# A change to a kernel

A Trainium2 kernel in Tile. Each change is traced through the code before it is run; then its result is given, and at the end why.

## The inputs

From the reference program:

~~~python
kernel_name = 'mk_conv_preact_d4_conv_nchw192_2e6538'
~~~

The reference program's inputs, by name, type and shape:

~~~text
x: float32 [32, 192, 56, 56]
L0_conv_Wqkv: float32 [192, 576]
L0_conv_bqkv: float32 [576]
L0_conv_proj_w: float32 [192, 192]
L0_conv_proj_b: float32 [192]
L0_conv_dwc_w: float32 [192, 1, 3, 3]
L0_conv_dwc_b: float32 [192]
L0_conv_an_bias: float32 [6, 49, 7, 7]
L0_conv_na_bias: float32 [6, 49, 7, 7]
L0_conv_ah_bias: float32 [1, 6, 49, 56, 1]
L0_conv_aw_bias: float32 [1, 6, 49, 1, 56]
L0_conv_ha_bias: float32 [1, 6, 56, 1, 49]
L0_conv_wa_bias: float32 [1, 6, 1, 56, 49]
L1_conv_Wk: float32 [192, 192]
L1_conv_Wv: float32 [192, 192]
L1_conv_Wr: float32 [192, 192]
L1_conv_Wo: float32 [192, 192]
L1_conv_ln_g: float32 [192]
L1_conv_ln_b: float32 [192]
L1_conv_w_decay: float32 [192]
L1_conv_u: float32 [192]
L2_conv_offset: float32 [48, 2]
L3_conv_z: float32 [1, 32, 55, 55]
L3_conv_W1: float32 [64, 32]
L3_conv_b1: float32 [64]
L3_conv_f1: float32 [1, 64, 1, 1]
L3_conv_W2: float32 [64, 64]
L3_conv_b2: float32 [64]
L3_conv_f2: float32 [1, 64, 1, 1]
L3_conv_W3: float32 [192, 64]
L3_conv_deltas: float32 [1, 192, 1, 1]
L3_conv_shift: float32 [1, 192, 1, 1]
L3_conv_bias: float32 [1, 192, 1, 1]
L3_conv_distance_map: float32 [1, 1, 55, 55]
~~~

## The kernel

This version passes the check below. Parts that the changes do not touch are left out, as marked.

~~~python
import math
from contextlib import ExitStack
import numpy as np
import concourse.bass as bass
import concourse.tile as tile
from concourse import mybir
from concourse._compat import with_exitstack
F32 = mybir.dt.float32
I32 = mybir.dt.int32
AF = mybir.ActivationFunctionType
ALU = mybir.AluOpType
AX = mybir.AxisListType
# ... lines 13 to 16 left out
S = 56
# ... lines 18 to 28 left out
POOL = 7
PAIR = 2 * AG
HA = HEADS * AG
GROUP = C // 32
GN_EPS = 1e-5
LN_EPS = 1e-5
KRON = POOL * POOL
WIDTHS = (16, 16, 16, 8)
# ... lines 37 to 41 left out
KH = KS // 2
PERIOD = 83
NF = PERIOD // 2 + 1
BANK = 512
def _resize_matrix():
    at = (np.arange(S) + 0.5) * POOL / S - 0.5
    w = np.maximum(0.0, 1.0 - np.abs(at[:, None] - np.arange(POOL)[None, :]))
    return w / w.sum(1, keepdims=True)
def _constants():
# ... lines 51 to 62 left out
    same = np.kron(np.eye(C // GROUP), np.ones((GROUP, GROUP))) / GROUP
    two = [same[:, 0:128], np.concatenate([same[:, 128:C], same[:, 128:C]], 1)]
    norm4 = np.zeros((128, 2, 2, 128))
    for t in range(2):
        norm4[:, 0, t] = two[t][0:128]
        norm4[0:64, 1, t] = norm4[64:128, 1, t] = 0.5 * two[t][128:C]
# ... lines 69 to 71 left out
    return {
        "spread": spread,
        "norm4": norm4.reshape(128, 4, 128),
# ... lines 75 to 80 left out
        "mean": np.full((T, T), 1.0 / C),
# ... lines 82 to 84 left out
def _spectral_constants():
# ... lines 86 to 97 left out
    back = 2 * np.pi / PERIOD * np.outer(u, p + KH)
    cos, sin = np.cos(back), np.sin(back)
# ... lines 100 to 107 left out
    same = np.arange(2 * R)[:, None] // R == np.arange(2 * R)[None, :] // R
# ... lines 109 to 129 left out
class _Norm:
    def __init__(self, nc, pool, psum, group, tag):
        self.nc, self.pool, self.psum, self.group, self.tag = nc, pool, psum, group, tag
    def tile(self, name, shape):
        return self.pool.tile(shape, F32, name=name, tag=f"gn_{name}", bufs=2)
    def __call__(self, st):
        nc = self.nc
        mv = self.tile("mv", [T, 2, 2])
        for t in range(2):
            nc.vector.bn_aggr(mv[:, t, :], st[:, t].rearrange("p a b -> p (a b)"))
        ps = self.psum.tile([T, BANK], F32, name="gn_ps", tag=self.tag)
        nc.tensor.matmul(ps[:, 0:2], self.group, mv[:, :, 0], start=True, stop=True)
        mean = self.tile("mean", [T, 2])
        nc.vector.tensor_copy(mean, ps[:, 0:2])
        d = self.tile("d", [T, 2])
        nc.vector.tensor_tensor(d, mv[:, :, 0], mean, ALU.subtract)
        nc.vector.tensor_tensor(d, d, d, ALU.mult)
        nc.vector.tensor_tensor(d, d, mv[:, :, 1], ALU.add)
        ps2 = self.psum.tile([T, BANK], F32, name="gn_ps2", tag=self.tag)
        nc.tensor.matmul(ps2[:, 0:2], self.group, d, start=True, stop=True)
        rs = self.tile("rs", [T, 2])
        nc.vector.tensor_scalar(rs, ps2[:, 0:2], GN_EPS, None, ALU.add)
        nc.scalar.activation(rs, rs, AF.Ln)
        nc.scalar.activation(rs, rs, AF.Exp, scale=-0.5)
        nb = self.tile("nb", [T, 2])
        nc.vector.scalar_tensor_tensor(nb, mean, -1.0, rs, ALU.mult, ALU.mult)
        return mean, rs, nb
@with_exitstack
def make_filter(ctx: ExitStack, tc: tile.TileContext, a, consts, filt, spectra):
    nc = tc.nc
    cp = ctx.enter_context(tc.tile_pool(name="f_c", bufs=1))
    wp = ctx.enter_context(tc.tile_pool(name="f_w", bufs=2))
# ... lines 162 to 194 left out
    def sine(ps, b, f):
# ... lines 196 to 200 left out
        nc.vector.tensor_scalar(m, m, BIG, None, ALU.subtract)
# ... lines 202 to 221 left out
    for t in range(2):
        decay = wp.tile([T, P2], F32, name="decay", tag="decay")
        nc.scalar.activation(decay, dist, AF.Exp, scale=nd[:, t : t + 1])
# ... lines 225 to 234 left out
    NI, PR = 16, 2 * (S + 1)
# ... lines 236 to 240 left out
    def psum():
        return pp.tile([128, BANK], F32, name="ps", tag="ps")
    for c0 in range(0, C, 2 * NI):
# ... lines 244 to 250 left out
        _rows_to_spectra(nc, psum, t, f1, y, NI // 2)
        g = wp.tile([84, 2 * NI, 2, 42], F32, name="g", tag="g")
        for i0, m in _batches(NI):
            for i in range(2):
                ps = psum()
# ... lines 256 to 263 left out
def attention(ctx: ExitStack, tc: tile.TileContext, a, k, x1):
# ... lines 265 to 267 left out
    xp = ctx.enter_context(tc.tile_pool(name="a_x", bufs=2))
    wp = ctx.enter_context(tc.tile_pool(name="a_w", bufs=2))
    sp = ctx.enter_context(tc.tile_pool(name="a_s", bufs=2))
    pp = ctx.enter_context(tc.tile_pool(name="a_p", bufs=4, space=PSUM))
    mm = nc.tensor.matmul
# ... lines 273 to 275 left out
    def psum():
        return pp.tile([128, 2, BANK], F32, name="ps", tag="ps")
# ... lines 278 to 280 left out
            nc.sync.dma_start(out=to(t), in_=ap)
        return t
    def all_of(t):
        return t
    pairs = _Pairs(nc, cp)
    qkv, qkvb = a["L0_conv_Wqkv"], a["L0_conv_bqkv"]
    def taking(name, col):
        return (
            const(f"{name}_a", [128, C], (all_of, qkv[0:128, col : col + C])),
            const(
                f"{name}_c",
                [65, C],
                (lambda t: t[0:64], qkv[128:C, col : col + C]),
                (lambda t: t[64:65], qkvb[col : col + C].unsqueeze(0)),
            ),
        )
    def giving(name, row):
        w = a["L0_conv_WqkvT"]
        return (
            const(f"{name}_a", [128, C + 1], (all_of, w[row : row + 128])),
            const(f"{name}_c", [64, C + 1], (all_of, w[row + 128 : row + C])),
        )
    wq, wv = taking("wq", 0), taking("wv", 2 * C)
    wqT, wkT = giving("wqT", 0), giving("wkT", C)
    proj = pairs.blocks("proj", a["L0_conv_proj_w"])
    pb, dwb = pairs.vector("pb", a["L0_conv_proj_b"]), pairs.vector("dwb", a["L0_conv_dwc_b"])
    dw = a["L0_conv_dwc_w"].rearrange("p o h w -> p (o h w)")
    dww = const(
        "dww",
        [128, 2, 9],
        (lambda t: t[:, 0, :], dw[0:128]),
        (lambda t: t[UP, 1, :], dw[128:C]),
        (lambda t: t[LOW, 1, :], dw[128:C]),
    )
    ident = const("ident", [128, 128], (all_of, k["ident"]))
    norm4 = const("norm4", [128, 4, 128], (all_of, k["norm4"]))
    heads = const("heads", [PAIR, 2 * HD], (all_of, k["heads"]))
    NK = len(WIDTHS)
    xs_a = [cp.tile([128, S * w], F32, name=f"xs_a{j}", tag=f"xs_a{j}") for j, w in enumerate(WIDTHS)]
    xs_c = [cp.tile([128, S * w], F32, name=f"xs_c{j}", tag=f"xs_c{j}") for j, w in enumerate(WIDTHS)]
    for j, w in enumerate(WIDTHS):
        nc.sync.dma_start(out=xs_c[j][64:KC], in_=k["spread"][:, S * STARTS[j] : S * (STARTS[j] + w)])
    def coefficients(name, grid, cols, rows):
        t = cp.tile([128, 2 * NK, HA], F32, name=name, tag=name)
        nc.gpsimd.memset(t, 0.0)
        g = grid.rearrange("(y x) c -> y x c", x=POOL)
        for j, w in enumerate(WIDTHS):
            for h in range(2):
                y0, x0 = 3 * h, GRID[j]
                nc.sync.dma_start(out=t[65:93, 2 * j + h], in_=rows[28 * h : 28 * h + 28])
                nc.sync.dma_start(out=t[93 : 93 + w, 2 * j + h], in_=cols[STARTS[j] : STARTS[j] + w])
                for y in range(4):
                    nc.sync.dma_start(out=t[109 + 4 * y : 113 + 4 * y, 2 * j + h], in_=g[y0 + y, x0 : x0 + 4])
        return t
    gk_c = coefficients("gk_c", a["anT"], a["awT"], a["ahT"])
    gq_c = coefficients("gq_c", a["naT"], a["waT"], a["haT"])
    agents_b = [
        (
            cp.tile([128, 4 * AG], F32, name=f"ag_a{i}", tag=f"ag_a{i}"),
            cp.tile([64, 2 * AG], F32, name=f"ag_c{i}", tag=f"ag_c{i}"),
        )
        for i in range(2)
    ]
    v_a = cp.tile([128, S + 2, S + 2], F32, name="v_a", tag="v_a")
    v_c = cp.tile([128, S // 2 + 2, S + 2], F32, name="v_c", tag="v_c")
    for t in (*agents_b[0], *agents_b[1], v_a, v_c):
        nc.gpsimd.memset(t, 0.0)
    def small(name, shape):
        return sp.tile(shape, F32, name=name, tag=name)
    def by_half(t):
        return t.rearrange("p (h y) x -> p h y x", h=2)
    def sizes(j):
        w = WIDTHS[j]
        return w, 28 * w, 28 * w // SUB
    def block(ps, j):
        w, n, _ = sizes(j)
        return ps[:, :, :n].rearrange("p h (y x) -> p h y x", x=w)
    def load(b):
        x = xp.tile([128, S, S], F32, name="x_a", tag="x_a"), xp.tile([128, S // 2, S], F32, name="x_c", tag="x_c")
        nc.sync.dma_start(out=x[0], in_=a["x"][b, 0:128])
# ... lines 361 to 367 stand in the diff
            nc.vector.bn_stats(st_a[:, i], flat[0][:, i * 448 : (i + 1) * 448])
        for i in range(4):
            nc.vector.bn_stats(st_c[:, i], flat[1][:, i * 392 : (i + 1) * 392])
# ... lines 371 to 399 stand in the diff
        fours = small("fours", [64, 2 * POOL, POOL])
        for h, r in HALVES:
            nc.vector.tensor_reduce(
                fours[:, h * POOL : (h + 1) * POOL], by_x[1][r].rearrange("p (w y) q -> p w q y", y=4), AX.X, ALU.add
            )
        nc.vector.tensor_tensor(
# ... lines 406 to 414 stand in the diff
        for i, cols in enumerate((slice(0, 128), slice(128, C))):
            n = (128, 64)[i]
            for s in range(2):
                mm(ps[:n, i, :AG], wq[s][:, cols], pools[s], start=(s == 0), stop=(s == 1))
        for h in range(HEADS):
            t, i = divmod(h, 4)
            r = slice(i * HD, (i + 1) * HD)
            nc.scalar.mul(ag[t][r, i * AG : (i + 1) * AG], ps[r, t, :AG], HD**-0.5)
        return ag
    def seen(ag, w, to_c, name):
        ps = psum()
        for i, cols in enumerate((slice(0, 128), slice(128, C + 1))):
            n = (128, 65)[i]
            mm(ps[:n, i, : 4 * AG], w[0][:, cols], ag[0], start=True, stop=True)
            mm(ps[:n, i, 4 * AG : HA], w[1][:, cols], ag[1], start=True, stop=True)
        g = small(name, [128, HA])
        nc.scalar.copy(g, ps[:, 0, :HA])
        nc.scalar.copy(to_c[0:65], ps[0:65, 1, :HA].unsqueeze(1).to_broadcast([65, 2 * NK, HA]))
        return g
    def normed(x, rs, nb, j):
        w, n, _ = sizes(j)
        cols = slice(STARTS[j], STARTS[j] + w)
        nc.scalar.activation(
            xs_a[j].rearrange("p (y x) -> p y x", x=w), x[0][:, :, cols], AF.Identity, bias=nb[:, 0:1], scale=rs[:, 0:1]
        )
        for h, r in HALVES:
            nc.scalar.activation(
                xs_c[j][0:64, h * n : (h + 1) * n].rearrange("p (y x) -> p y x", x=w),
                x[1][r, :, cols],
                AF.Identity,
                bias=nb[r, 1:2],
                scale=rs[r, 1:2],
            )
    def find_v(j):
        w, n, _ = sizes(j)
        cols = slice(1 + STARTS[j], 1 + STARTS[j] + w)
        half = [slice(h * n, (h + 1) * n) for h in range(2)]
        ps = psum()
        for h in range(2):
            mm(ps[:, h, :n], wv[0][:, 0:128], xs_a[j][:, half[h]], start=True, stop=False)
            mm(ps[:, h, :n], wv[1][:, 0:128], xs_c[j][0:65, half[h]], start=False, stop=True)
        nc.scalar.copy(by_half(v_a[:, 1 : S + 1, cols]), block(ps, j))
        flat = wp.tile([128, 3, CH], F32, name="v", tag="v", bufs=2)
        nc.scalar.copy(flat[:, 0:2, :n], ps[:, :, :n])
        ps = psum()
        for h, r in HALVES:
            mm(ps[r, 0, :n], wv[0][:, 128:C], xs_a[j][:, half[h]], start=True, stop=False)
        for h, r in HALVES:
            mm(ps[r, 0, :n], wv[1][:, 128:C], xs_c[j][0:65, half[h]], start=False, stop=True)
        nc.scalar.copy(v_c[:, 1:29, cols], ps[:, 0, :n].rearrange("p (y x) -> p y x", x=w))
        nc.scalar.copy(flat[:, 2, :n], ps[:, 0, :n])
        nc.scalar.copy(v_c[UP, 29, cols], ps[LOW, 0, 0:w])
        nc.scalar.copy(v_c[LOW, 0, cols], ps[UP, 0, n - w : n])
        return flat
    def convolve(j):
        w, n, _ = sizes(j)
        o = []
        for t, (v, rows) in enumerate(((v_a, S), (v_c, S // 2))):
            dst = wp.tile([128, rows, w], F32, name="o", tag=f"o{t}{j}", bufs=1)
            def tap(i):
                y, x = i // 3, STARTS[j] + i % 3
                return v[:, y : y + rows, x : x + w]
            nc.scalar.activation(dst, tap(4), AF.Identity, bias=dwb[:, t : t + 1], scale=dww[:, t, 4:5])
            for i in (0, 1, 2, 3, 5, 6, 7, 8):
                nc.vector.scalar_tensor_tensor(dst, tap(i), dww[:, t, i : i + 1], dst, ALU.mult, ALU.add)
            o.append(dst.rearrange("p y x -> p (y x)"))
        return o
    def weigh(j, g, low, sums):
        _, n, _ = sizes(j)
        prs = []
        for p in range(3):
            cols = slice(p * PAIR, (p + 1) * PAIR)
            ps = psum()
            for h in range(2):
                px = slice(h * n, (h + 1) * n)
                mm(ps[P2, h, :n], g[:, cols], xs_a[j][:, px], start=True, stop=False)
                mm(ps[P2, h, :n], gk_c[0:KC, 2 * j + h, cols], xs_c[j][0:KC, px], start=False, stop=True)
            nc.vector.tensor_reduce(low[:, j, p : p + 1], ps[P2, :, :n], AX.XY, ALU.max, negate=True)
            pr = wp.tile([PAIR, 2, CH], F32, name="pr", tag="weights", bufs=5)
            nc.scalar.activation(
                pr[:, :, :n], ps[P2, :, :n], AF.Exp, bias=low[:, j, p : p + 1], accum_out=sums[:, j, p : p + 1]
# ... lines 496 to 498 left out
    def turn(j, prs, v):
        _, _, ns = sizes(j)
        vT = wp.tile([SUB, 4, 3 * 128], F32, name="vT", tag="vT")
        for s0 in range(0, ns, 2):
            ps = psum()
# ... lines 504 to 508 left out
        prT = wp.tile([SUB, 8, HA], F32, name="prT", tag="turned", bufs=2)
        for q in range(0, 2 * ns, 2):
            ps = psum()
# ... lines 512 to 519 left out
    def gather(j, prT, vT, got):
        _, _, ns = sizes(j)
        ps = psum()
        for p in range(3):
            out = ps[P2, 0, p * 64 : (p + 1) * 64]
            for q in range(2 * ns):
                h, s = divmod(q, ns)
                c = h * 128 + p * 64 if p < 2 else 256 + h * 64
                mm(out, prT[:, q, p * PAIR : (p + 1) * PAIR], vT[:, s, c : c + 64], start=(q == 0), stop=(q == 2 * ns - 1))
        nc.vector.tensor_copy(got[:, j], ps[P2, 0, :C])
    def join(low, sums, got):
        m = small("m", [PAIR, 3])
        nc.vector.tensor_reduce(m, low.rearrange("p j a -> p a j"), AX.X, ALU.min)
        f = small("f", [PAIR, NK, 3])
        nc.vector.tensor_tensor(f, m.unsqueeze(1).to_broadcast([PAIR, NK, 3]), low, ALU.subtract)
        nc.scalar.activation(f, f, AF.Exp)
        nc.vector.tensor_tensor(sums, sums, f, ALU.mult)
        den = small("den", [PAIR, 3])
        nc.vector.tensor_reduce(den, sums.rearrange("p j a -> p a j"), AX.X, ALU.add)
        nc.vector.reciprocal(den, den)
        nc.vector.tensor_tensor(f, f, den.unsqueeze(1).to_broadcast([PAIR, NK, 3]), ALU.mult)
        by_pair = got.rearrange("p j (a d) -> p (j a) d", a=3)
        nc.vector.tensor_tensor(
            by_pair, by_pair, _bc(f.rearrange("p j a -> p (j a)"), [PAIR, NK * 3, 2 * HD]), ALU.mult
        )
        values = small("values", [PAIR, 3, 2 * HD])
        nc.vector.tensor_reduce(values.rearrange("p a d -> p (a d)"), got.rearrange("p j c -> p c j"), AX.X, ALU.add)
        nc.vector.tensor_tensor(values, values, heads.unsqueeze(1).to_broadcast([PAIR, 3, 2 * HD]), ALU.mult)
        return values
    def ask(j, g):
        _, _, ns = sizes(j)
        pq = wp.tile([SUB, 8, HA], F32, name="pq", tag="turned", bufs=2)
        for q0 in range(0, 2 * ns, 4):
            for q in range(q0, q0 + 4, 2):
                ps = psum()
                for i in range(2):
                    px = slice((q + i) * SUB, (q + i + 1) * SUB)
                    mm(ps[:SUB, i, :HA], xs_a[j][:, px], g, start=True, stop=False)
                    mm(ps[:SUB, i, :HA], xs_c[j][0:KC, px], gq_c[0:KC, 2 * j + (q + i) // ns], start=False, stop=True)
                by_head = ps[:SUB, :, :HA].rearrange("p i (h g) -> p i h g", g=AG)
                mx = sp.tile([SUB, 2, HEADS], F32, name="mx", tag="mx", bufs=4)
                nc.vector.tensor_reduce(mx, by_head, AX.X, ALU.max)
                nc.vector.tensor_tensor(
                    pq[:, q : q + 2].rearrange("p i (h g) -> p i h g", g=AG),
                    by_head,
                    _bc(mx, [SUB, 2, HEADS, AG]),
                    ALU.subtract,
                )
            flat = pq[:, q0 : q0 + 4].rearrange("p i c -> p (i c)")
            rows = flat.rearrange("p (r g) -> p r g", g=AG)
            nc.scalar.activation(flat, flat, AF.Exp)
            sm = sp.tile([SUB, 4 * HEADS], F32, name="sm", tag="sm", bufs=4)
            nc.vector.tensor_reduce(sm, rows, AX.X, ALU.add)
            nc.vector.reciprocal(sm, sm)
            nc.vector.tensor_tensor(rows, rows, _bc(sm, [SUB, 4 * HEADS, AG]), ALU.mult)
        return pq
    def turn_back(j, pq):
        _, n, ns = sizes(j)
        out = []
        for p in range(3):
            ps = psum()
            for q in range(2 * ns):
                h, s = divmod(q, ns)
                nc.tensor.transpose(
                    ps[P2, h, s * SUB : (s + 1) * SUB], pq[:, q, p * PAIR : (p + 1) * PAIR], ident[:SUB, :SUB]
                )
            t = wp.tile([PAIR, 2, CH], F32, name="pqT", tag="weights", bufs=5)
            nc.scalar.copy(t[:, :, :n], ps[P2, :, :n])
            out.append(t)
        return out
    def answer(j, pqT, values, o):
        _, n, _ = sizes(j)
        ps = psum()
        for h in range(2):
            for p, r in HALVES:
                mm(ps[r, h, :n], values[:, p], pqT[p][:, h, :n], start=True, stop=True)
        got = o[0].rearrange("p (h n) -> p h n", h=2)
        nc.vector.tensor_tensor(got, got, ps[:, :, :n], ALU.add)
        ps = psum()
        for h, r in HALVES:
            mm(ps[r, 0, :n], values[:, 2], pqT[2][:, h, :n], start=True, stop=True)
        nc.vector.tensor_tensor(o[1], o[1], ps[:, 0, :n], ALU.add)
    def project(j, o, x):
        w, n, _ = sizes(j)
        cols = slice(STARTS[j], STARTS[j] + w)
        srcs = [[o[0][:, :n]], [o[0][:, n:]], [o[1]]]
        ps = psum()
        pairs.outer(proj, [[ps[:, h, :n]] for h in range(2)], srcs)
        xv = by_half(x[0][:, :, cols])
        nc.vector.scalar_tensor_tensor(xv, block(ps, j), pb[:, 0:1], xv, ALU.add, ALU.add)
        ps = psum()
        pairs.inner(proj, [ps[:, 0, :n]], srcs)
        xv = x[1][:, :, cols]
        nc.vector.scalar_tensor_tensor(
# ... lines 614 to 662 stand in the diff
class _Pairs:
    def __init__(self, nc, pool):
        self.nc, self.pool = nc, pool
    def blocks(self, name, ap):
        nc = self.nc
        aa = self.pool.tile([128, 128], F32, name=f"{name}_aa", tag=f"{name}_aa")
        ca = self.pool.tile([128, 128], F32, name=f"{name}_ca", tag=f"{name}_ca")
        ac = self.pool.tile([128, 64], F32, name=f"{name}_ac", tag=f"{name}_ac")
        cc = self.pool.tile([128, 128], F32, name=f"{name}_cc", tag=f"{name}_cc")
        nc.gpsimd.memset(cc, 0.0)
        nc.sync.dma_start(out=aa, in_=ap[0:128, 0:128])
        nc.sync.dma_start(out=ac, in_=ap[0:128, 128:C])
        for r in (slice(0, 64), slice(64, 128)):
            nc.sync.dma_start(out=ca[r], in_=ap[128:C, 0:128])
            nc.sync.dma_start(out=cc[r, r], in_=ap[128:C, 128:C])
        return aa, ca, ac, cc
    def vector(self, name, ap):
        t = self.pool.tile([128, 2], F32, name=name, tag=name)
        self.nc.sync.dma_start(out=t[:, 0:1], in_=ap[0:128].unsqueeze(1))
        for r in (slice(0, 64), slice(64, 128)):
            self.nc.sync.dma_start(out=t[r, 1:2], in_=ap[128:C].unsqueeze(1))
        return t
    def outer(self, w, outs, srcs):
        aa, ca, _, _ = w
        mm = self.nc.tensor.matmul
        for t in range(2):
            for h, out in enumerate(outs[t]):
                mm(out, aa, srcs[t][h], start=True, stop=False)
        for h in range(len(outs[0])):
            for t, r in enumerate((slice(0, 64), slice(64, 128))):
                mm(outs[t][h], ca[r], srcs[2][h][r], start=False, stop=True)
    def inner(self, w, outs, srcs):
        _, _, ac, cc = w
        mm = self.nc.tensor.matmul
        for h, out in enumerate(outs):
            mm(out, cc, srcs[2][h], start=True, stop=False)
        for h, out in enumerate(outs):
            for t, r in enumerate((slice(0, 64), slice(64, 128))):
                mm(out[r], ac, srcs[t][h], start=False, stop=True)
@with_exitstack
def scan_pairs(ctx: ExitStack, tc: tile.TileContext, a, k, x1, x2, rs2, wogT, count):
    nc = tc.nc
    NB = x1.shape[0]
    cp = ctx.enter_context(tc.tile_pool(name="s_c", bufs=1))
    kp = ctx.enter_context(tc.tile_pool(name="s_k", bufs=3 * NM))
    wp = ctx.enter_context(tc.tile_pool(name="s_w", bufs=12))
    sp = ctx.enter_context(tc.tile_pool(name="s_s", bufs=2))
    pp = ctx.enter_context(tc.tile_pool(name="s_p", bufs=4, space=PSUM))
    pairs = _Pairs(nc, cp)
    blocks = pairs.blocks
    def small(name, shape):
        return cp.tile(shape, F32, name=name, tag=name)
    def turned():
        ps = pp.tile([128, 2, BANK], F32, name="ps", tag="ps")
        return ps, ps[:, :, :HM], [ps[:, h, :HM] for h in range(2)]
    def parts(t):
        return [t[:, h * HM : (h + 1) * HM] for h in range(2)]
    wo = [small("wo_a", [128, C]), small("wo_c", [64, C])]
    lg = [small("lg_a", [128, 1]), small("lg_c", [64, 1])]
    lb = [small("lb_a", [128, 1]), small("lb_c", [64, 1])]
    cen = [small("cen_a", [128, C]), small("cen_c", [64, C])]
    for i, r in enumerate((slice(0, 128), slice(128, C))):
        nc.sync.dma_start(out=wo[i], in_=a["L1_conv_WoT"][r])
        nc.sync.dma_start(out=lg[i], in_=a["L1_conv_ln_g"][r].unsqueeze(1))
        nc.sync.dma_start(out=lb[i], in_=a["L1_conv_ln_b"][r].unsqueeze(1))
        nc.sync.dma_start(out=cen[i], in_=k["centre"][r])
    cb = small("cb", [128, 2])
    ps, _, _ = turned()
    for out, cols in ((ps[:, 0, 0:1], slice(0, 128)), (ps[0:64, 0, 1:2], slice(128, C)), (ps[64:128, 0, 1:2], slice(128, C))):
        for i in range(2):
            nc.tensor.matmul(out, wo[i][:, cols], lb[i], start=(i == 0), stop=(i == 1))
    nc.vector.tensor_copy(cb, ps[:, 0, 0:2])
    for i in range(2):
        nc.vector.tensor_scalar(wo[i], wo[i], lg[i], None, ALU.mult)
    for i, r in enumerate((slice(0, 128), slice(128, C))):
        n = (128, 64)[i]
        ps, _, _ = turned()
        for s in range(2):
            nc.tensor.matmul(ps[:n, 0, :C], cen[s][:, r], wo[s], start=(s == 0), stop=(s == 1))
        turn = wp.tile([128, C], F32, name="turn", tag="turn", bufs=1)
# ... lines 743 to 745 left out
    wog, centre, mean_w, group = (
        blocks("wog", wogT), blocks("cen", k["centre"]), blocks("mean", k["mean192"]), blocks("grp", k["group192"])
# ... lines 748 to 750 left out
    nc.scalar.activation(eu, eu, AF.Exp)
    w = small("w", [128, 2])
    nc.scalar.activation(w, wd, AF.Exp)
    nc.vector.tensor_scalar(w, w, -1.0, None, ALU.mult)
    decay, near, far = small("decay", [128, 2]), small("near", [128, 2]), small("far", [128, 2])
    nc.scalar.activation(far, w, AF.Exp)
    z = small("z", [128, 2])
# ... lines 758 to 767 left out
    nc.vector.tensor_tensor(near, near, far, ALU.subtract)
    nc.vector.tensor_tensor(near, near, z, ALU.mult)
    nc.vector.tensor_tensor(decay, near, far, ALU.add)
    eps = small("eps", [128, 1])
    nc.vector.memset(eps, 4.0 * LN_EPS)
    kept_a, kept_c = small("kept_a", [128, 2, NB // 4, 2]), small("kept_c", [128, 2, NB // 4])
    fine = small("fine", [128, NB // 2])
# ... lines 775 to 795 left out
    def norm(st):
        mv = sp.tile([128, 3, 2], F32, name="mv", tag="mv")
        for t in range(3):
            nc.vector.bn_aggr(mv[:, t, :], st[:, t].rearrange("p a b -> p (a b)"))
        src = [mv[:, t, 0:1] for t in range(3)]
        mean = sp.tile([128, 3], F32, name="mean", tag="mean")
        d = sp.tile([128, 3], F32, name="d", tag="d")
        for step in range(2):
            ps, _, _ = turned()
            for t, r in enumerate((slice(0, 64), slice(64, 128))):
                nc.tensor.matmul(ps[:, t, 1:2], group[0], src[t], start=True, stop=False)
                nc.tensor.matmul(ps[:, t, 1:2], group[1][r], src[2][r], start=False, stop=True)
            pairs.inner(group, [ps[:, 1, 2:3]], [[s] for s in src])
            if step == 0:
                nc.vector.tensor_copy(mean[:, 0:2], ps[:, :, 1])
                nc.vector.tensor_copy(mean[:, 2:3], ps[:, 1, 2:3])
                nc.vector.tensor_tensor(d, mv[:, :, 0], mean, ALU.subtract)
                nc.vector.tensor_tensor(d, d, d, ALU.mult)
                nc.vector.tensor_tensor(d, d, mv[:, :, 1], ALU.add)
                src = [d[:, t : t + 1] for t in range(3)]
            else:
                rs = sp.tile([128, 3], F32, name="rs", tag="rs")
                nc.vector.tensor_scalar(rs[:, 0:2], ps[:, :, 1], GN_EPS, None, ALU.add)
                nc.vector.tensor_scalar(rs[:, 2:3], ps[:, 1, 2:3], GN_EPS, None, ALU.add)
        nc.scalar.activation(rs, rs, AF.Ln)
        nc.scalar.activation(rs, rs, AF.Exp, scale=-0.5)
        nb = sp.tile([128, 3], F32, name="nb", tag="nb")
        nc.vector.scalar_tensor_tensor(nb, mean, -1.0, rs, ALU.mult, ALU.mult)
        return mean, rs, nb
# ... lines 825 to 830 left out
    nxt = stats_for(0)
    for p in range(NB // 2):
        _, rs, nb = nxt
# ... lines 834 to 837 left out
        def normed(m, rs=rs, nb=nb, p=p):
            xs = load(p, m)
            xn = [wp.tile([128, MC], F32, name="xn", tag="t") for _ in range(3)]
            for t in range(3):
                nc.scalar.activation(xn[t], xs[t], AF.Identity, bias=nb[:, t : t + 1], scale=rs[:, t : t + 1])
            return xs, [parts(t) for t in xn]
        def scan(m, t, carry, rev):
            b, e = bv[m][t], ek[m][t]
            c = eu[:, of(t)]
            got = []
            for i, src in enumerate((b, e)):
# ... lines 849 to 853 left out
                if rev:
                    out, data = out[:, ::-1], src[:, ::-1]
                else:
                    data = src[:, :]
                nc.vector.tensor_tensor_scan(out, decay[:, of(t)].to_broadcast([128, MC]), data, at, ALU.mult, ALU.add)
                nc.gpsimd.tensor_copy(at, s[:, last : last + 1])
                nc.vector.scalar_tensor_tensor(before, src, c, before, ALU.mult, ALU.add)
                got.append(before)
            return got
        def inverse(den, m, t, which, seen=seen):
            nc.scalar.activation(den, den, AF.Ln)
            nc.scalar.activation(den, den, AF.Exp, scale=-1.0, accum_out=seen[:, which, 3 * m + t : 3 * m + t + 1])
# ... lines 866 to 872 left out
        for m in range(NM):
            _, xn = normed(m)
            for tiles in ((0, 1), (2,)):
                for wt in (wk, wv):
                    ps = [turned() for _ in tiles]
# ... lines 878 to 881 left out
                    for t, (_, both, _) in zip(tiles, ps):
                        if wt is wk:
                            nc.scalar.activation(
                                ek[m][t].rearrange("p (h n) -> p h n", h=2), both, AF.Exp,
# ... lines 886 to 896 left out
        if p + 1 < NB // 2:
            nxt = stats_for(p + 1)
        carry = start()
        st2 = new_stats("st2")
        for m in reversed(range(NM)):
            xs, xn = normed(m)
            h = y[m]
            for tiles in ((0, 1), (2,)):
                ps = [turned() for _ in tiles]
# ... lines 906 to 909 left out
                for t, (_, both, _) in zip(tiles, ps):
                    g = wp.tile([128, MC], F32, name="g", tag="t")
                    nc.scalar.activation(
                        g.rearrange("p (h n) -> p h n", h=2), both, AF.Exp, scale=-1.0,
                        accum_out=seen[:, 3, 3 * m + t : 3 * m + t + 1],
                    )
                    nc.scalar.activation(g, g, AF.Ln, bias=1.0)
                    nc.scalar.activation(g, g, AF.Exp, scale=-1.0)
# ... lines 918 to 924 left out
            for tiles in ((0, 1), (2,)):
                ps = [turned() for _ in tiles]
# ... lines 927 to 936 left out
            for tiles in ((0, 1), (2,)):
                pv, po = [turned() for _ in tiles], [turned() for _ in tiles]
# ... lines 939 to 944 left out
                for t, (_, var, _), (_, out, _) in zip(tiles, pv, po):
                    rd = wp.tile([128, MC], F32, name="rd", tag="t")
                    rdh = rd.rearrange("p (h n) -> p h n", h=2)
                    nc.scalar.activation(rdh, var, AF.Ln, bias=eps)
                    nc.scalar.activation(rd, rd, AF.Exp, scale=-0.5)
# ... lines 950 to 955 left out
        mean, rs, _ = norm(st2)
# ... lines 957 to 959 left out
        nc.vector.tensor_copy(row, _bc(mean, [128, 3, S]))
# ... lines 961 to 964 left out
        nc.vector.tensor_reduce(fine[:, p : p + 1], seen.rearrange("p a b -> p (a b)"), AX.X, ALU.min)
# ... lines 966 to 969 left out
    bad = small("bad", [128, 1])
    nc.vector.tensor_reduce(bad, fine, AX.X, ALU.min)
# ... lines 972 to 974 left out
    ones = small("ones", [128, 1])
    nc.vector.memset(ones, 1.0)
    ps, _, _ = turned()
# ... lines 978 to 980 left out
def scan_guarded(ctx: ExitStack, tc: tile.TileContext, a, k, x1, x2, rs2):
# ... lines 982 to 986 left out
    wp = ctx.enter_context(tc.tile_pool(name="g_w", bufs=2))
    sp = ctx.enter_context(tc.tile_pool(name="g_s", bufs=2))
# ... lines 989 to 1001 left out
    mean_w = const("mean_w", [T, T], k["mean"])
    norm = _Norm(nc, sp, pp, group, "mm")
    cb = cp.tile([T, 2], F32, name="cb", tag="cb")
    for t in range(2):
        pc = pp.tile([T, BANK], F32, name="pc", tag="mm")
# ... lines 1007 to 1013 left out
    nc.scalar.activation(w, wd, AF.Exp)
# ... lines 1015 to 1025 left out
    def wkv(kc, vc, t, carry, num, den, rev):
# ... lines 1027 to 1044 left out
        nc.gpsimd.tensor_tensor(b2, kc, o[:, 1:], ALU.subtract)
        nc.vector.tensor_tensor(a3, o[:, 0:L], o[:, 1:], ALU.subtract)
        nc.scalar.activation(b2, b2, AF.Exp)
        nc.scalar.activation(a2, a3, AF.Exp, bias=w[:, t : t + 1])
        nc.scalar.activation(a3, a3, AF.Exp, bias=nu[:, t : t + 1])
# ... lines 1050 to 1057 left out
    nxt = load(0)
    for b in range(NB):
        x = nxt
        if b + 1 < NB:
            nxt = load(b + 1)
# ... lines 1063 to 1066 left out
        _, rs, nb = norm(st)
        def normed(j, x=x, rs=rs, nb=nb):
            xn = wp.tile([T, 2, CH], F32, name="xn", tag="xn")
            for t in range(2):
                nc.scalar.activation(
                    xn[:, t, :],
                    x[:, t, j * CH : (j + 1) * CH],
                    AF.Identity,
                    bias=nb[:, t : t + 1],
                    scale=rs[:, t : t + 1],
                )
            return xn
        def through(wt, xn, t):
            ps = pp.tile([T, BANK], F32, name="ps", tag="mm")
# ... lines 1081 to 1085 left out
        for t in range(2):
            kt, vt, nf, df = (hp.tile([T, N], F32, name=n, tag="half") for n in ("kt", "vt", "nf", "df"))
            carry = None
            for j in range(NJ):
                cs = slice(j * CH, (j + 1) * CH)
                xn = normed(j)
# ... lines 1092 to 1095 left out
            for j in reversed(range(NJ)):
# ... lines 1097 to 1100 left out
                xn = normed(j)
                er = wp.tile([T, CH], F32, name="er", tag="gate")
                nc.scalar.activation(er, through(wr, xn, t), AF.Exp, scale=-1.0)
# ... lines 1104 to 1126 left out
                nc.scalar.activation(rd, pv[:, :CH], AF.Ln, bias=eps)
                nc.scalar.activation(rd, rd, AF.Exp, scale=-0.5)
# ... lines 1129 to 1135 left out
        mean, rs, _ = norm(st2)
# ... lines 1137 to 1139 left out
        nc.vector.tensor_copy(row, _bc(mean, [T, 2, S]))
# ... lines 1141 to 1147 left out
def channel_blocks(ctx: ExitStack, tc: tile.TileContext, a, k, x2, rs2, spectra, out):
    nc = tc.nc
    NB = out.shape[0]
    NI, NG = NB // 2, NB // 4
    PR = 2 * (S + 1)
    cp = ctx.enter_context(tc.tile_pool(name="d_c", bufs=1))
    xp = ctx.enter_context(tc.tile_pool(name="d_x", bufs=15))
    wp = ctx.enter_context(tc.tile_pool(name="d_w", bufs=2))
    sp = ctx.enter_context(tc.tile_pool(name="d_s", bufs=2))
# ... lines 1157 to 1162 left out
    ones, lags, diff_y, diff_x, at = (const(n, k[n]) for n in ("ones_rows", "lags", "diff_y", "diff_x", "at_rows"))
    eps = cp.tile([PR, 1], F32, name="eps", tag="eps")
    nc.vector.memset(eps, GN_EPS)
# ... lines 1166 to 1174 left out
    nc.vector.tensor_scalar(rnd, rnd, BIG, None, ALU.subtract)
    gs = cp.tile([PR, NP * 2, 3], F32, name="gs", tag="gs")
    nc.vector.tensor_tensor(off, off, rnd, ALU.subtract)
# ... lines 1178 to 1181 left out
    nc.scalar.activation(gs, gs, AF.Exp, scale=-2.0)
    gsum = cp.tile([PR, NP * 2], F32, name="gsum", tag="gsum")
    nc.vector.tensor_reduce(gsum, gs, AX.X, ALU.add)
# ... lines 1185 to 1199 left out
    def matrices(n):
        if n in made:
            return made[n]
        got = []
        for d, diff in ((1, diff_y), (0, diff_x)):
# ... lines 1205 to 1215 left out
                ps = pp.tile([128, BANK], F32, name="ps", tag="ps", bufs=4)
# ... lines 1217 to 1219 left out
            got.append(mat)
        made.clear()
        made[n] = got
        return got
    def psum():
        return pp.tile([128, BANK], F32, name="ps", tag="ps", bufs=4)
    class Group:
        pass
    def begin(n):
        q = Group()
        q.n, q.x, q.padded = n, [], []
        q.scale = sp.tile([2 * S, GROUP, NG, 2], F32, name="scale", tag="scale")
        for i in range(2):
            nc.sync.dma_start(
                out=q.scale[S * i : S * (i + 1)], in_=rs2[n * GROUP : (n + 1) * GROUP, i].partition_broadcast(S)
# ... lines 1235 to 1239 left out
    def shift(q, j):
# ... lines 1241 to 1245 left out
        turned = wp.tile([2 * S, NG, 2, S + 1], F32, name="turned", tag="turned")
        for g0 in range(0, NG, 4):
            n = min(4, NG - g0)
            ps = psum()
# ... lines 1250 to 1257 left out
            nc.vector.tensor_tensor(
                turned[:, g0 : g0 + n].rearrange("p g s h -> p (g s) h"),
                ps[: 2 * S, : n * PR].rearrange("p (g h) -> p g h", h=S + 1),
                _bc(q.scale[:, j, g0 : g0 + n].rearrange("p g s -> p (g s)"), [2 * S, 2 * n, S + 1]),
                ALU.mult,
            )
        for g0 in range(0, NG, 4):
            n = min(4, NG - g0)
            ps = psum()
            for g in range(n):
                nc.tensor.matmul(
                    ps[:PR, g * 2 * S : (g + 1) * 2 * S],
                    turned[:, g0 + g].rearrange("p s h -> p (s h)"),
# ... lines 1271 to 1276 left out
        nc.vector.tensor_reduce(q.sums[:, 0, j, :], x, AX.X, ALU.add)
        q.x.append(x)
    def means(q, i):
        ps = psum()
# ... lines 1281 to 1283 left out
    def middle(q):
        q.mean = sp.tile([PR, NI], F32, name="mean", tag="mean")
        nc.vector.tensor_copy(q.mean, means(q, 0))
    def centre(q, j):
        t = padded[(q.n * GROUP + j) % len(padded)]
        nc.vector.tensor_tensor(t[:, :, 0:S], q.x[j], _bc(q.mean, [PR, NI, S]), ALU.subtract)
        sq = wp.tile([PR, NI, S], F32, name="sq", tag="sq")
        nc.scalar.activation(sq, t[:, :, 0:S], AF.Square)
        nc.vector.tensor_reduce(q.sums[:, 1, j, :], sq, AX.X, ALU.add)
        q.padded.append(t)
    def spread(q):
        q.rs = sp.tile([PR, NI], F32, name="rs", tag="rs")
        nc.scalar.activation(q.rs, means(q, 1), AF.Ln, bias=eps)
        nc.scalar.activation(q.rs, q.rs, AF.Exp, scale=-0.5)
    def convolve(q, j):
        c = q.n * GROUP + j
        y = wp.tile([128, NI, 2, 42], F32, name="y", tag="y")
        _rows_to_spectra(nc, psum, q.padded[j], f1, y, NG)
        real, imag = (wp.tile([84, NI, 2, 42], F32, name=n, tag=n) for n in ("real", "imag"))
        gr, gi = (q.g[:, j, i, :].unsqueeze(1) for i in range(2))
        for i0, n in _batches(NI):
# ... lines 1305 to 1316 left out
            nc.vector.tensor_tensor(to[0], a0, a1, ALU.subtract)
# ... lines 1318 to 1322 left out
        for i0 in range(0, NI, 4):
            n = min(4, NI - i0)
            ps = psum()
# ... lines 1326 to 1338 left out
        for i0 in range(0, NI, 8):
            n = min(8, NI - i0)
            ps = psum()
            got = ps[:PR, : n * S].rearrange("p (g w) -> p g w", w=S)
            for m in range(2):
                nc.tensor.matmul(got, f4[:, m, :], z[:, i0 : i0 + n, m, :], start=(m == 0), stop=(m == 1))
            o = wp.tile([PR, 8, S], F32, name="o", tag="o")[:, :n]
            nc.vector.tensor_tensor(o, got, _bc(q.rs[:, i0 : i0 + n], [PR, n, S]), ALU.mult)
# ... lines 1347 to 1351 left out
    before = None
    for n in range(C // GROUP + 1):
        q = begin(n) if n < C // GROUP else None
        for j in range(GROUP):
# ... lines 1356 to 1364 left out
            if before is not None:
                convolve(before, j)
        if q is not None:
            spread(q)
        before = q
def _batches(n):
    parts = -(-n // 6)
    at = [i * n // parts for i in range(parts + 1)]
    return [(i, j - i) for i, j in zip(at, at[1:])]
def _rows_to_spectra(nc, psum, padded, f1, y, ng):
    flat = padded.rearrange("p g w -> p (g w)")
    for g0 in range(0, ng, 3):
        n = min(3, ng - g0)
        ps = psum()
# ... lines 1379 to 1382 left out
        got = ps[:, : n * 168].rearrange("p (g s m u) -> p g s m u", s=2, m=2, u=42)
        for i in range(2):
            for m in range(2):
                nc.scalar.copy(
                    y[64 * m : 64 * m + 64, 2 * g0 + i : 2 * (g0 + n) : 2], got[64 * i : 64 * i + 64, :, :, m, :]
# ... lines 1388 to 1445 left out
~~~

## The check

Each version is built for the chip and then run in the instruction-level simulator with its race detector on. The run must end, and the outputs must be finite and agree with the reference within bounds. A version can fail by a data race, a semaphore race, a deadlock, NaN or inf, wrong values, a read of memory that it has not written, or a refusal by the build. The simulator fills memory that was never written with NaN and refuses most reads of bytes that still belong to an earlier tile. Tile gives a tile its slot at its first write; tiles of one tag take their slots in the order in which the code first writes them, while other ready work may be reordered; a deadlock over slots is found when the kernel is built. The race detector takes semaphore waits and drains, with what follows from them, as order. Queue order serves between TensorE's matmuls and transposes, except in the row-tile case below; on another engine it does not order a compute instruction's write after an earlier compute instruction's read, whatever the distance. It also counts as data races, when nothing orders them, two engines on one PSUM bank and 32-partition quadrant, reads included; two matmuls from different row tiles of one tiling mode into one bank and quadrant; and two Pool instructions in which different Q7 cores both read or both write the same 16 partitions, the cores being counted from each operand's start partition. A wait on an engine's compute instruction covers its earlier compute instructions. Most reads of SBUF or PSUM bytes last written under another tensor's name are refused, padding included.

## Change 1, to the kernel above

~~~diff
--- before.py
+++ after.py
@@ -361,7 +361,7 @@
         for h, r in HALVES:
             nc.sync.dma_start(out=x[1][r], in_=a["x"][b, 128:C, 28 * h : 28 * h + 28])
         return x
-    def statistics(x):
+    def moments(x):
         st_a, st_c = small("st_a", [128, 7, 6]), small("st_c", [128, 4, 6])
         flat = [t.rearrange("p y x -> p (y x)") for t in x]
         for i in range(7):
@@ -371,29 +371,12 @@
         mv = small("mv", [128, 2, 2])
         nc.vector.bn_aggr(mv[:, 0], st_a.rearrange("p a b -> p (a b)"))
         nc.vector.bn_aggr(mv[:, 1], st_c.rearrange("p a b -> p (a b)"))
-        def grouped(src):
-            ps = psum()
-            for t in range(2):
-                for s in range(2):
-                    mm(ps[:, 0, t : t + 1], norm4[:, 2 * s + t], src[s], start=(s == 0), stop=(s == 1))
-            return ps[:, 0, 0:2]
-        mean = small("mean", [128, 2])
-        nc.vector.tensor_copy(mean, grouped([mv[:, t, 0:1] for t in range(2)]))
-        d = small("d", [128, 2])
-        nc.vector.tensor_tensor(d, mv[:, :, 0], mean, ALU.subtract)
-        nc.vector.tensor_tensor(d, d, d, ALU.mult)
-        nc.vector.tensor_tensor(d, d, mv[:, :, 1], ALU.add)
-        rs, nb = small("rs", [128, 2]), small("nb", [128, 2])
-        nc.vector.tensor_scalar(rs, grouped([d[:, t : t + 1] for t in range(2)]), GN_EPS, None, ALU.add)
-        nc.scalar.activation(rs, rs, AF.Ln)
-        nc.scalar.activation(rs, rs, AF.Exp, scale=-0.5)
-        nc.vector.scalar_tensor_tensor(nb, mean, -1.0, rs, ALU.mult, ALU.mult)
-        rs64 = small("rs64", [128, 2])
-        nc.vector.tensor_scalar(rs64, rs, 1.0 / (S // POOL) ** 2, None, ALU.mult)
         pool_a, pool_c = small("pool_a", [128, AG]), small("pool_c", [65, AG])
         by_x = [wp.tile([128, n, POOL], F32, name="by_x", tag=f"by_x{n}", bufs=1) for n in (S, S // 2)]
         for t in range(2):
-            nc.vector.tensor_reduce(by_x[t].rearrange("p y q -> p (y q)"), x[t].rearrange("p y (q x) -> p (y q) x", x=8), AX.X, ALU.add)
+            nc.vector.tensor_reduce(
+                by_x[t].rearrange("p y q -> p (y q)"), x[t].rearrange("p y (q x) -> p (y q) x", x=8), AX.X, ALU.add
+            )
         nc.vector.tensor_reduce(
             pool_a.rearrange("p (w q) -> p w q", w=POOL), by_x[0].rearrange("p (w y) q -> p w q y", y=8), AX.X, ALU.add
         )
@@ -406,9 +389,33 @@
             pool_c[0:64].rearrange("p (w q) -> p w q", w=POOL), fours[:, 0::2], fours[:, 1::2], ALU.add
         )
         nc.vector.memset(pool_c[64:65], 1.0)
+        return mv, (pool_a, pool_c)
+    def grouped(src):
+        ps = psum()
+        for t in range(2):
+            for s in range(2):
+                mm(ps[:, 0, t : t + 1], norm4[:, 2 * s + t], src[s], start=(s == 0), stop=(s == 1))
+        return ps[:, 0, 0:2]
+    def spread_of(mv):
+        mean = small("mean", [128, 2])
+        nc.vector.tensor_copy(mean, grouped([mv[:, t, 0:1] for t in range(2)]))
+        d = small("d", [128, 2])
+        nc.vector.tensor_tensor(d, mv[:, :, 0], mean, ALU.subtract)
+        nc.vector.tensor_tensor(d, d, d, ALU.mult)
+        nc.vector.tensor_tensor(d, d, mv[:, :, 1], ALU.add)
+        return mean, d
+    def scaling(mean, d, pools):
+        pool_a, pool_c = pools
+        rs, nb = small("rs", [128, 2]), small("nb", [128, 2])
+        nc.vector.tensor_scalar(rs, grouped([d[:, t : t + 1] for t in range(2)]), GN_EPS, None, ALU.add)
+        nc.scalar.activation(rs, rs, AF.Ln)
+        nc.scalar.activation(rs, rs, AF.Exp, scale=-0.5)
+        nc.vector.scalar_tensor_tensor(nb, mean, -1.0, rs, ALU.mult, ALU.mult)
+        rs64 = small("rs64", [128, 2])
+        nc.vector.tensor_scalar(rs64, rs, 1.0 / (S // POOL) ** 2, None, ALU.mult)
         nc.vector.tensor_scalar(pool_a, pool_a, rs64[:, 0:1], nb[:, 0:1], ALU.mult, ALU.add)
         nc.vector.tensor_scalar(pool_c[0:64], pool_c[0:64], rs64[0:64, 1:2], nb[0:64, 1:2], ALU.mult, ALU.add)
-        return rs, nb, (pool_a, pool_c)
+        return rs, nb
     def find_agents(b, pools):
         ag = agents_b[b % 2]
         ps = psum()
@@ -614,49 +621,60 @@
             xv, ps[:, 0, :n].rearrange("p (y x) -> p y x", x=w), pb[:, 1:2], xv, ALU.add, ALU.add
         )
     nxt = load(0)
-    rs, nb, pools = statistics(nxt)
+    mv, pools = moments(nxt)
+    rs, nb = scaling(*spread_of(mv), pools)
     ag = find_agents(0, pools)
     gk = seen(ag, wkT, gk_c, "gk_a")
     for j in range(NK):
         normed(nxt, rs, nb, j)
+    v = {0: find_v(0), 1: find_v(1)}
     for b in range(NB):
         x, more = nxt, b + 1 < NB
         if more:
             nxt = load(b + 1)
         low, sums, got = small("low", [PAIR, NK, 3]), small("sums", [PAIR, NK, 3]), small("got", [PAIR, NK, C])
-        o, turned, v = {}, {}, {0: find_v(0)}
+        o, turned, asked, back = {}, {}, {}, {}
         for j in range(NK):
             prs = weigh(j, gk, low, sums)
             if j == 0:
                 gq = seen(ag, wqT, gq_c, "gq_a")
-            if j > 0:
+            else:
                 gather(j - 1, *turned[j - 1], got)
-            if j + 1 < NK:
-                v[j + 1] = find_v(j + 1)
-            if j > 0:
-                o[j - 1] = convolve(j - 1)
             turned[j] = turn(j, prs, v[j])
-        asked, back = {}, {}
-        for t in range(NK + 2):
+            if j + 2 < NK:
+                v[j + 2] = find_v(j + 2)
+            if j == NK - 1:
+                asked[0] = ask(0, gq)
+                if more:
+                    mv, pools = moments(nxt)
+            o[j] = convolve(j)
+        for t in range(1, NK + 2):
             if t < NK:
                 asked[t] = ask(t, gq)
-            if t == 0:
+            if t == 1:
                 gather(NK - 1, *turned[NK - 1], got)
-                o[NK - 1] = convolve(NK - 1)
                 values = join(low, sums, got)
-            if 1 <= t <= NK:
+                if more:
+                    mean, d = spread_of(mv)
+            if t <= NK:
                 back[t - 1] = turn_back(t - 1, asked[t - 1])
+            if more and t >= NK:
+                v[t - NK] = find_v(t - NK)
             if t >= 2:
                 project(t - 2, o[t - 2], x)
-            if 1 <= t <= NK:
+            if t <= NK:
                 answer(t - 1, back[t - 1], values, o[t - 1])
             if more and t == 1:
-                rs, nb, pools = statistics(nxt)
+                rs, nb = scaling(mean, d, pools)
             if more and t == 2:
                 ag = find_agents(b + 1, pools)
+                normed(nxt, rs, nb, 0)
+            if more and t == 3:
                 gk = seen(ag, wkT, gk_c, "gk_a")
-            if more and t >= 2:
-                normed(nxt, rs, nb, t - 2)
+                normed(nxt, rs, nb, 1)
+                normed(nxt, rs, nb, 2)
+            if more and t == 4:
+                normed(nxt, rs, nb, 3)
         nc.sync.dma_start(out=x1[b, 0:128], in_=x[0].rearrange("p y x -> p (y x)"))
         for h, r in HALVES:
             nc.sync.dma_start(out=x1[b, 128:C, 1568 * h : 1568 * h + 1568], in_=x[1][r].rearrange("p y x -> p (y x)"))
~~~

### Trace

1. The hunks in order.
 - Hunk 1: `statistics` is renamed `moments`.
 - Hunk 2: `grouped`, the mean and `rs` work leave it. `moments` keeps `mv`, `by_x`, `fours`, `pool_a`, `pool_c`. The `tensor_reduce` is only re-wrapped.
 - Hunk 3: new `grouped` (one tile of tag "ps"), `spread_of` (tags "mean", "d") and `scaling` (tags "rs", "nb", "rs64", in-place on the pools).
 - Hunk 4: before the loop, `find_v(0)` and `find_v(1)` run (tag "v", `bufs=2`). In the strip loop, `turn(j)` now precedes `find_v(j + 2)`, and `convolve(j)` ends the trip. At j = 3, `ask(0, gq)` and `moments(nxt)` move into the first loop. The second loop runs t = 1..5, with `gather(NK - 1, ...)` at t = 1 after `ask(1)`; `normed` and `find_v` of the next image are respread over t = 2..5.

2. Names and values of the split statistics. `mv, pools = moments(nxt)` feeds `spread_of(mv)`, which reads `mv[:, :, 0]` and `mv[:, :, 1]`, both written by the two `bn_aggr` calls. `scaling` unpacks `pools`, recomputes `rs`, `nb`, `rs64`, and scales the pools before `find_agents` reads them. Within a trip the calls are `moments` at j = 3, `spread_of` at t = 1, `scaling` at t = 1 and `find_agents` at t = 2, so each value exists when read. `sp` has `bufs=2` and one image's set is pending at a time, which closes the small tags. The operands are the same ones on the same engines: VectorE for PSUM reads, ScalarE for Ln and Exp.

3. Strip data `v_a`, `v_c`. `convolve(j)` reads columns `STARTS[j]` to `STARTS[j] + w + 1`, so it needs strip j + 1's first column. At j = 0, strips 0 and 1 come from before the loop and strip 2 from `find_v(2)`. At j = 1 strip 3 has been written; at j = 2 and 3 nothing more is needed. Does the next image's `find_v(0)` at t = 4 overwrite taps still wanted? All four `convolve` calls are in the first loop, so every reader is earlier in the code and Tile orders the overwrite behind them.

4. Slots of tag "v", `bufs=2`. Live at entry: v0, v1. At j = 0 `turn(0, prs, v[0])` finishes v0, then `find_v(2)` takes its slot. At j = 1 `turn(1)` frees v1 for v3. By j = 3 all are read. At t = 4 and t = 5 the new v0 and v1 take the two slots. This tag balances.

5. `xs_a[j]`, `xs_c[j]` overwritten by `normed`. The last readers are `ask(j)`: ask 0 at j = 3, ask 1 at t = 1, ask 2 at t = 2, ask 3 at t = 3. The writes are strip 0 at t = 2, strips 1 and 2 at t = 3, strip 3 at t = 4, each later in the code than its reader. `find_v(0)` at t = 4 and `find_v(1)` at t = 5 read strips normalised at t = 2 and t = 3. `gk_c` is rewritten at t = 3, after the last `weigh`; `gq_c` is rewritten at the next j = 0, after all `ask` calls.

6. Tag "turned", the one whose order moved most. Writers are `prT = wp.tile([SUB, 8, HA], F32, name="prT", tag="turned", bufs=2)` in `turn` and `pq = wp.tile([SUB, 8, HA], F32, name="pq", tag="turned", bufs=2)` in `ask`. Two slots, first writes in code order.
 - j = 0: prT0 takes slot 0.
 - j = 1: `gather(0, ...)` is prT0's last read; prT1 takes slot 1.
 - j = 2: `gather(1)` ends prT1; prT2 takes slot 0.
 - j = 3: `gather(2)` ends prT2; prT3 takes slot 1. Then `asked[0] = ask(0, gq)`: pq0 takes slot 0.
 - Now live: prT3, wanted by `gather(NK - 1, *turned[NK - 1], got)`, and pq0, wanted by `turn_back(0, asked[0])`.
 - t = 1: the first statement is `asked[t] = ask(t, gq)`, so pq1 needs a third slot. Both `gather(3)` and `turn_back(0)` stand below it in the same trip.

7. Could the scheduler rescue this by running `gather(3)` before pq1's first write? `gather` depends on prT3, vT and a PSUM tile, not on pq1, so it could be pulled ahead if its PSUM tile were obtainable. `pp` has `bufs=4`, tag "ps", each tile `[128, 2, BANK]`, which is 4 KiB, two banks; four of them fill all eight banks. First writes of "ps" follow code order, so `ask(1)`'s tiles come before `gather(3)`'s.

8. How many "ps" tiles does `ask(1)` take? One per `for q in range(q0, q0 + 4, 2)`, hence ns in all. The line defining `SUB` is left out, but the printed code bounds it. Strip 1 has w = 16, n = 28 * 16 = 448; `pq` has SUB on partitions, so SUB is at most 128 and at least four pieces are needed to cover 448 pixels. `pq` holds 8 pieces for `2 * ns`, so ns is at most 4. Therefore ns = 4, SUB = 112, and four tiles: A, B, C, D.

9. Each is released only after this statement reads it through `by_head`: `nc.vector.tensor_tensor(pq[:, q : q + 2]..., by_head, _bc(mx, ...), ALU.subtract)`. That is the write into pq1. A's subtract is pq1's first write and needs a "turned" slot. The matmuls into A to D and the four `mx` reductions can run (`mx` has `bufs=4`), then everything stops there: B, C, D also write pq1.
 - `gather(3)` needs the fifth "ps" tile, hence a release of A, B, C or D.
 - That release needs pq1's slot.
 - pq1's slot needs the release of prT3 by `gather(3)`, or of pq0 by `turn_back(0)`.
 - `turn_back(0)` also begins with `ps = psum()`, behind `gather(3)` in tag order.
 The circle is closed. Earlier "ps" tiles belong to `turn(3)` and `ask(0)` and finish by themselves, yet they only supply A to D.

10. Comparison with the old order: there `ask(0)` was followed by `gather(3)` in the t = 0 trip, so prT3 was gone when pq1 asked for a slot, with only pq0 live. The new trip shifts `ask` one step ahead of `gather(3)` and leaves `bufs=2` in place. The demand is three live tiles against two slots, in the first image already.

11. The remaining places. Tag "weights", `bufs=5`: the last `weigh` tiles are read by `turn(3)`, before any pqT; at t = 2 `turn_back(1)` wants three more after `answer(0)` has finished its three, so it fits. Tags `o{t}{j}`, `bufs=1`: `project` of each strip precedes the next image's `convolve`, including strip 3 at t = 5. Tag "vT" has the pool's two slots, and vT3 alone is waiting for `gather(3)`.

12. Weighing. The data order of the change holds in every place followed, so values and races are not the first trouble. The slot circle between "turned" and "ps" does not depend on engine timing: `ask(1)` fills all four PSUM tiles and waits for a slot that only later PSUM users can free. It should be met while the kernel is being built, before any simulation, as a deadlock over slots.

Verdict before the run: it deadlocks (chance of passing: 4 in 100).

### Result

The version deadlocked.

~~~text
DeadlockException: Deadlock detected!
Tile x_a_2065 (needed by I-2067, InstDMACopy from kernel.py::360) is waiting for a slot of tag 'x_a' (without tag= or offset=, a tile's tag is its name) of pool 'a_x' (bufs=2); all of that tag's slots are held by x_a_1080, x_a_956.
Tile x_c_2066 (needed by I-2068, InstDMACopy from kernel.py::362) is waiting for a slot of tag 'x_c' (without tag= or offset=, a tile's tag is its name) of pool 'a_x' (bufs=2); all of that tag's slots are held by x_c_1081, x_c_957.
Tile pq_1631 (needed by I-1639, InstTensorTensor from kernel.py::569) is waiting for a slot of tag 'turned' of pool 'a_w' (bufs=2); all of that tag's slots are held by pq_1540, prT_1523.
Tile ps_1674 (needed by I-1675, InstMatmult from kernel.py::535) is waiting for a slot of tag 'ps' (without tag= or offset=, a tile's tag is its name) of pool 'a_p' (bufs=4); all of that tag's slots are held by ps_1632, ps_1640, ps_1653, ps_1661.
If the tiles on a line above must be live at the same time, raise bufs= for their tag or give some of them another tag.
  line 1460, in kernel: with tile.TileContext(nc) as tc:
~~~

## Trying a fix

Steps 6 to 9 found it: `pq_1631` is pq1, held out by `prT_1523` and `pq_1540`; `ps_1632`, `ps_1640`, `ps_1653`, `ps_1661` are A to D; `ps_1674` is `gather(3)`'s. The two x lines follow. Hoisting that gather above `ask(1)` frees prT3 without a third slot.

~~~diff
--- before.py
+++ after.py
@@ -650,8 +650,9 @@
             o[j] = convolve(j)
         for t in range(1, NK + 2):
+            if t == 1:
+                gather(NK - 1, *turned[NK - 1], got)
             if t < NK:
                 asked[t] = ask(t, gq)
             if t == 1:
-                gather(NK - 1, *turned[NK - 1], got)
                 values = join(low, sums, got)
                 if more:
~~~

`gather(3)` now needs only PSUM tiles that `turn(3)` and `ask(0)` release, and prT3's slot then serves pq1. Later, `turn_back(t - 1)` frees the slot for `ask(t + 1)`, so two suffice. No tile or byte is added. What remains is a second fault behind the deadlock, in the respread `normed`, `find_v` or `moments`; the printed readers all precede their overwrites, so passing is likely. Chance of passing: 88 in 100.

The patched version passed the check.

The run confirms that releasing prT3 before `ask(1)` clears the build, and the rest of change 1 passes with it; the patched version was not run on a chip. The patch cures the fault. It gives up `ask(1)` standing ahead of `gather(3)`; `ask(0)` still does. A third "turned" slot, with `bufs=3` on both `prT` and `pq`, is another place, but whether SBUF has room for it is not shown.

## Why change 1 failed

The rule is the check's: tiles of one tag are first written in code order, so A to D of `ask(1)` come before the "ps" tile of `gather(3)`. While the subtracts that read them wait for pq1's slot, they hold all four "ps" slots, and the gather that would free prT3 gets none. Before the change, `gather(NK - 1, ...)` followed `ask(0)` in the t = 0 trip, ahead of `ask(1)`, so prT3 was released in time.

On a chip. The build stops while the instructions are being ordered, so no program exists and nothing reaches a chip.

The trace in hindsight. The forecast of a deadlock was right, by the real cause. Steps 6 to 9 decided it, and they hold.

Step 8 inferred SUB, whose line is left out, from printed bounds; the message's four "ps" holders agree with the four tiles it counted. Step 7's question, whether the scheduler could pull `gather(3)` ahead, is settled by its PSUM tile still waiting in the message.

The failing version never reached the simulator, so its result says nothing of the value and race arguments in steps 2 to 5. The patched version passed with the lines of those steps unchanged.

To carry over. When a software pipeline moves a producer one trip ahead of a consumer, count the live tiles of each shared tag at every first write, against `bufs`. Then check whether the consumer that would free a slot must itself wait for a slot, of that tag or another, that the stalled producer holds; here these were the PSUM tiles of tag "ps".
